# A change to a kernel

A Trainium2 kernel in raw Bass. Each change is traced through the code before it is run; then its result is given, and at the end why.

## The inputs

From the reference program:

~~~python
kernel_name = 'mk_gnn_resnorm_d2_gnn_r8_612c65'
~~~

The reference program's inputs, by name, type and shape:

~~~text
x: float32 [12500, 96]
src: int32 [400000]
dst: int32 [400000]
edge_attr_32: float32 [400000, 32]
L0_gnn_We: float32 [32, 96]
L0_gnn_be: float32 [96]
L0_gnn_W1: float32 [96, 96]
L0_gnn_b1: float32 [96]
L0_gnn_W2: float32 [96, 96]
L0_gnn_b2: float32 [96]
L0_gnn_gamma: float32 [96]
L0_gnn_beta: float32 [96]
~~~

## The kernel

This version passes the check below. Parts that the changes do not touch are left out, as marked.

~~~python
from contextlib import ExitStack
import concourse.bass as bass
from concourse import mybir
# ... lines 4 to 9 stand in the diff
P = 128
EPS = 1e-5
def gnn_kernel(nc, x, src, dst, ea, We, be, W1, b1, W2, b2, gamma, beta, out):
    N, F = x.shape
    E, D = ea.shape
    WINDOWS = -(-N // P)
    TAIL = N - (WINDOWS - 1) * P
    G = 5
    SUPER = G * P
    SUPERS = E // SUPER
    RING = 5
    TURNS = SUPERS // RING
    ROWS = SUPERS // RING
    assert E % (SUPER * RING) == 0 and ROWS <= P and 4 * D == P and F * G <= 512
    FD = F + 1
    GROUP = 4
    GROUPS = -(-WINDOWS // GROUP)
    GN = GROUP * P
# ... lines 28 to 33 stand in the diff
    assert SPAN % 4 == 0
    span_dram = nc.dram_tensor("span_scratch", (TURNS, SPAN), I32, kind="Internal").ap()
    with ExitStack() as ctx:
        def sb(name, shape, dt=F32):
            return ctx.enter_context(nc.sbuf_tensor(name, shape, dt))
        def sem(name):
            return ctx.enter_context(nc.semaphore(name))
        bank = [ctx.enter_context(nc.psum_tensor(f"bank{i}", [P, 512], F32)) for i in range(8)]
        eaT_ps = bank[0]
        seg_ps = [bank[3], bank[4]]
        emb_ps = [bank[1], bank[2]]
        ident = sb("ident", [P, P])
        node_i = sb("node_i", [P, P], I32)
# ... lines 47 to 58 stand in the diff
        span_w = sb("span_w", [ROWS, RING, 2], I32)
        span = sb("span", [1, TURNS * SPAN], I32)
        xs = sb("xs", [P, WINDOWS * F])
        agg = sb("agg", [P, WINDOWS * FD])
# ... lines 63 to 70 left out
        cols = sb("cols", [F, 4])
        idx = sb("idx", [P, RING * G], U32)
# ... lines 73 to 84 stand in the diff
        bnt = sb("bnt", [F, 1])
        lst = sb("lst", [P, GROUP, 6])
        lmv = sb("lmv", [P, GROUP, 2])
        lroot = sb("lroot", [P, GROUP])
# ... lines 89 to 96 stand in the diff
        s_w = sem("s_w")
        s_wz = sem("s_wz")
        s_xz = sem("s_xz")
        s_iota = sem("s_iota")
        s_const = sem("s_const")
        s_constf = sem("s_constf")
        s_flt = sem("s_flt")
        s_span = sem("s_span")
        s_spand = sem("s_spand")
# ... lines 106 to 111 stand in the diff
        gathered = [sem(f"gathered{s}") for s in range(RING)]
        rows_free = sem("rows_free")
# ... lines 114 to 118 left out
        hot_ready = sem("hot_ready")
        seg_done = sem("seg_done")
        acc_done = sem("acc_done")
# ... lines 122 to 130 left out
        m_2a = sem("m_2a")
# ... lines 132 to 142 left out
        s_g = sem("s_g")
# ... lines 144 to 146 left out
        def hold(eng, semaphore, value):
            eng.wait_ge(semaphore, value)
            eng.sem_inc(held, 1)
        def nodes(t):
            return t.rearrange("(w p) f -> p w f", p=P)
        @block.sync
# ... lines 153 to 158 stand in the diff
            sp.dma_start(be_all[:, :], be.rearrange("(a f) -> a f", a=1).to_broadcast([P, F])).then_inc(s_x, 16)
            sp.wait_ge(s_wz, 1)
            for j in range(4):
                sp.dma_start(We4[j * D:(j + 1) * D, j * F:(j + 1) * F], We).then_inc(s_w, 16)
            sp.dma_start(W1_sb[:, :], W1).then_inc(s_w, 16)
            sp.dma_start(W2_sb[:, :], W2).then_inc(s_w, 16)
            for j, t in enumerate((b1, b2, gamma, beta)):
                sp.dma_start(cols[:, j:j + 1], t.rearrange("(f a) -> f a", a=1)).then_inc(s_w, 16)
            sp.wait_ge(s_span, 5)
            own = span_w[:, :, :].rearrange("r k s -> r (k s)")
            sp.dma_start(span_dram[:, 0:2 * RING], own).then_inc(s_spand, 16)
            sp.dma_start(span_dram[0:TURNS - 1, 2 * RING:SPAN], own[1:ROWS, 0:2]).then_inc(s_spand, 16)
            sp.dma_start(span_dram[TURNS - 1:TURNS, 2 * RING:SPAN], own[0:1, 0:2]).then_inc(s_spand, 16)
            sp.wait_ge(s_spand, 48)
# ... lines 173 to 187 stand in the diff
            sp.wait_ge(s_out, 32)
        @block.gpsimd
        def _(pool):
            nc.gpsimd.memset(xs3[:, WINDOWS - 1, :], 0.0).then_inc(s_xz, 1)
            nc.gpsimd.memset(We4[:, :], 0.0).then_inc(s_wz, 1)
            nc.gpsimd.memset(ident[:, :], 0.0).then_inc(s_iota, 1)
# ... lines 194 to 209 stand in the diff
                                bass.IndirectOffsetOnAxis(ap=idx[:, s * G + g:s * G + g + 1], axis=0),
                            ).then_inc(gathered[s], 16)
        def spans(eng, t):
# ... lines 213 to 221 stand in the diff
                    if b:
                        pe.wait_ge(idx_taken, 2 * ((b - 1) * G + g + 1))
# ... lines 224 to 229 stand in the diff
                def products():
                    for g in range(G):
                        mm = nc.tensor.matmul(seg_ps[s % 2][:, 0:width], hot3[s][:, g, :], rhs(g),
                                              start=(g == 0), stop=(g == G - 1))
                    return mm
                pe.wait_ge(hot_ready, k + 1)
                pe.wait_ge(acc_done, k + (2 if s == 0 else 1))
                products().then_inc(seg_done, 1)
                first, last = span_s
                with pe.If(last > first):
                    with pe.Fori(first, last):
                        pe.wait_ge(more_hot, pe.snap(pe_more) + 1)
                        products().then_inc(more_seg, 1)
                        pe.reg_add(pe_more, pe_more, 1)
                        hold(pe, more_acc, pe.snap(pe_more) + 1)
            def embed(t, s):
# ... lines 246 to 249 left out
                nc.tensor.transpose(eaT_ps[0:D, P:2 * P], ea_sb[:, s, P:P + D], ident[:, :]).then_inc(ea_turned, 1)
                pe.wait_ge(eaT_taken, k + 2)
                pe.wait_ge(rows_free, k + (RING if s == 0 else RING - 1))
                nc.tensor.matmul(emb_ps[s % 2][:, 0:4 * F], eaT[:, 0:P], We4[:, :], start=True, stop=True)
                nc.tensor.matmul(emb_ps[s % 2][:, 4 * F:5 * F], eaT[0:D, P:2 * P], We4[0:D, 0:F],
# ... lines 255 to 272 stand in the diff
                c = nw * P
                pe.wait_ge(m_h, j + 1)
# ... lines 275 to 280 left out
                nc.tensor.matmul(bank[5][0:F, 0:c], W1_sb[:, :], hT[:, 0:c], start=True, stop=True).then_inc(m_1, 1)
                pe.wait_ge(m_1a, j + 2)
                pe.wait_ge(m_2a, j + 1)
                nc.tensor.matmul(bank[6][0:F, 0:c], W2_sb[:, :], hid[:, 0:c], start=True, stop=True).then_inc(m_2, 1)
# ... lines 285 to 287 left out
            def back(j, nw):
                pe.wait_ge(b_a, j + 1)
                pe.wait_ge(b_y, j + 1)
                for i in range(nw):
                    tr = nc.tensor.transpose(bank[4][:, i * F:(i + 1) * F], yT[:, i * P:(i + 1) * P], ident[0:F, 0:F])
                tr.then_inc(b_T, 1)
# ... lines 294 to 305 stand in the diff
                k = t * RING + s
                act.wait_ge(embedded, k + 1)
# ... lines 308 to 318 stand in the diff
                    elif not last:
# ... lines 320 to 326 stand in the diff
            nc.scalar.activation(root[:, :], deg[:, :], ACT.Sqrt).then_inc(s_dega, 1)
            def mlp(j, nw):
                c = nw * P
                act.wait_ge(m_1, j + 2)
                act.wait_ge(m_2, j + 1)
                nc.scalar.activation(hid[:, 0:c], bank[5][0:F, 0:c], ACT.Relu, bias=cols[:, 0:1]).then_inc(m_1a, 1)
                act.wait_ge(m_2, j + 2)
                nc.scalar.activation(h2T[:, bass.ds(j * GN, c)], bank[6][0:F, 0:c], ACT.Identity, bias=cols[:, 1:2]).then_inc(m_2a, 1)
            act.sem_inc(m_2, 1)
            act.wait_ge(s_w, 160)
            with act.Fori(0, GROUPS - 1) as j:
                mlp(j, GROUP)
# ... lines 339 to 341 left out
            act.sem_inc(b_T, 1)
            act.wait_ge(s_bn, 5)
            def scale(j, nw):
                c = nw * P
                act.wait_ge(b_T, j + 1)
                nc.scalar.activation(yT[:, 0:c], h2T[:, bass.ds(j * GN, c)], ACT.Relu, bias=bn[:, 3:4], scale=bn[:, 2:3]).then_inc(b_a, 1)
# ... lines 348 to 355 left out
            with act.Fori(0, GROUPS) as j:
                ln_root(j + GROUPS)
# ... lines 358 to 363 stand in the diff
            dve.sem_inc(more_acc, 1)
            dve.sem_inc(m_Tc, 1)
            dve.sem_inc(b_y, 1)
            nc.vector.memset(msg[:, :, :], 1.0).then_inc(s_constf, 1)
            nc.vector.memset(lmv[:, :, :], 1.0).then_inc(s_constf, 1)
            dve.wait_ge(s_raw, 32)
            for n in ("dst", "src"):
                nc.vector.tensor_copy(flt[n], raw[n]).then_inc(s_flt, 1)
            dve.wait_ge(s_flt, 1)
            d3 = flt["dst"].rearrange("r (k e) -> r k e", e=SUPER)
            nc.vector.tensor_reduce(span_f[:, :, 0], d3, AX_X, ALU.min).then_inc(s_span, 1)
            nc.vector.tensor_reduce(span_f[:, :, 1], d3, AX_X, ALU.max).then_inc(s_span, 1)
            dve.wait_ge(s_span, 2)
            nc.vector.tensor_scalar(span_f[:, :, :], span_f[:, :, :], float(N - 1), None, ALU.min).then_inc(s_span, 1)
            dve.wait_ge(s_span, 3)
# ... lines 379 to 391 stand in the diff
                    for i, v in enumerate((srcv, dstv)):
                        dve.wait_ge(idx_turned, 2 * (b * G + g + 1))
# ... lines 394 to 409 stand in the diff
                d = dst_all[:, bass.ds(t * (RING * G) + s * G, G)].unsqueeze(2).to_broadcast([P, G, P])
                return nc.vector.scalar_tensor_tensor(
                    out=hot3[s], in0=d, scalar=base[:, bass.ds(w, 1)],
                    in1=node[:, :].unsqueeze(1).to_broadcast([P, G, P]), op0=ALU.subtract, op1=ALU.is_equal)
            def accumulate(k, t, s, span_s, width):
                def add(w):
                    a = agg[:, bass.ds(w * FD, width)]
                    return nc.vector.tensor_tensor(a, a, seg_ps[s % 2][:, 0:width], ALU.add)
                first, last = span_s
                dve.wait_ge(seg_done, k + 1)
                dve.wait_ge(acc_done, k + 2)
                add(first).then_inc(acc_done, 1)
                with dve.If(last > first):
                    with dve.Fori(first, last) as w:
                        n = dve.snap(dve_more)
                        one_hot(t, s, w + 1).then_inc(more_hot, 1)
                        dve.wait_ge(more_seg, n + 1)
# ... lines 427 to 453 stand in the diff
            dve.wait_ge(s_dega, 1)
            nc.vector.reciprocal(dis[:, :], root[:, :]).then_inc(s_deg, 1)
            def mlp(j, nw):
                c = nw * P
                dve.wait_ge(m_T, j + 1)
                nc.vector.tensor_tensor(hs[:, 0:nw, :],
                                        agg[:, bass.ds(j * (GROUP * FD), nw * FD)].rearrange("p (w f) -> p w f", f=FD)[:, :, 0:F],
                                        xs[:, bass.ds(j * (GROUP * F), nw * F)].rearrange("p (w f) -> p w f", f=F),
                                        ALU.add).then_inc(m_h, 1)
                dve.wait_ge(m_T, j + 2)
                dve.wait_ge(m_1, j + 1)
                nc.vector.tensor_copy(hT[:, 0:c], bank[4][0:F, 0:c]).then_inc(m_Tc, 1)
            dve.sem_inc(m_1, 1)
            dve.sem_inc(m_T, 1)
# ... lines 468 to 470 left out
            for c in range(N // BN):
                dve.wait_ge(m_2a, 1 + min(GROUPS, -(-(c + 1) * BN // GN)))
# ... lines 473 to 478 left out
            nc.vector.tensor_tensor(bn[:, 2:3], bn[:, 1:2], cols[:, 2:3], ALU.mult).then_inc(s_bn, 1)
            dve.wait_ge(s_bn, 3)
            nc.vector.tensor_tensor(bnt[:, :], mv[:, 0:1], bn[:, 2:3], ALU.mult).then_inc(s_bn, 1)
# ... lines 482 to 503 left out
            def first_norm(j, nw):
# ... lines 505 to 507 left out
                nc.vector.tensor_tensor(xw, xw, bank[4][:, 0:nw * F], ALU.add).then_inc(b_y, 1)
# ... lines 509 to 511 left out
                nc.vector.tensor_tensor(av, xw.rearrange("p (w f) -> p w f", f=F),
                                        dis[:, bass.ds(w0, nw)].unsqueeze(2).to_broadcast([P, nw, F]),
                                        ALU.mult).then_inc(ln, 2)
            dve.sem_inc(ln, 1)
            dve.wait_ge(s_deg, 3)
            with dve.Fori(0, GROUPS - 1) as j:
                first_norm(j, GROUP)
            first_norm(GROUPS - 1, LAST)
            dve.wait_ge(ln, GROUPS * CH + 1)
# ... lines 521 to 545 stand in the diff
                    xw = xs[:, bass.ds((w0 + i) * F, F)]
                    st = nc.vector.scalar_tensor_tensor(out=xw, in0=agg[:, bass.ds((w0 + i) * FD, F)],
                                                        scalar=dis[:, bass.ds(w0 + i, 1)], in1=xw,
# ... lines 549 to 552 left out
                dve.sem_inc(ln, 2)
                dve.sem_inc(s_res, 1)
# ... lines 555 to 577 left out
~~~

## The check

Each version is built for the chip and then run in the instruction-level simulator with its race detector on. The run must end, and the outputs must be finite and agree with the reference within bounds. A version can fail by a data race, a semaphore race, a deadlock, NaN or inf, wrong values, a read of memory that it has not written, or a refusal by the build. The simulator fills memory that was never written with NaN and refuses most reads of bytes that still belong to an earlier tile. The race detector takes semaphore waits and drains, with what follows from them, as order. Queue order serves between TensorE's matmuls and transposes, except in the row-tile case below; on another engine it does not order a compute instruction's write after an earlier compute instruction's read, whatever the distance. It also counts as data races, when nothing orders them, two engines on one PSUM bank and 32-partition quadrant, reads included; two matmuls from different row tiles of one tiling mode into one bank and quadrant; and two Pool instructions in which different Q7 cores both read or both write the same 16 partitions, the cores being counted from each operand's start partition. A wait on an engine's compute instruction covers its earlier compute instructions. Most reads of SBUF or PSUM bytes last written under another tensor's name are refused, padding included.

## Change 1, to the kernel above

~~~diff
--- before.py
+++ after.py
@@ -4,6 +4,8 @@
 F32 = mybir.dt.float32
 I32 = mybir.dt.int32
 U32 = mybir.dt.uint32
+BF16 = mybir.dt.bfloat16
+F16 = mybir.dt.float16
 ALU = mybir.AluOpType
 ACT = mybir.ActivationFunctionType
 AX_X = mybir.AxisListType.X
@@ -28,6 +30,22 @@
     LAST = WINDOWS - (GROUPS - 1) * GROUP
     BN = 500
     assert N % BN == 0 and GROUPS % 2 == 1
+    DENSE = 25
+    SUBN = 4
+    SUBS = DENSE * P // SUBN
+    SUBW = WINDOWS * SUBN
+    HALF = SUBW // 2
+    PER = 2
+    BTURNS = SUBS // (PER * RING)
+    CHUNKS = E // P
+    PAIRS = -(-CHUNKS // 2)
+    CG = -(-(SUBS + 2) // P)
+    SUBT = 12
+    HOTS = 4
+    assert SUBS % (PER * RING) == 0 and BTURNS < TURNS - 1 and SUBW <= 508 and WINDOWS % 2 == 0
+    a_dram = nc.dram_tensor("counts_scratch", (P, 2, SUBS, HALF), F32, kind="Internal").ap()
+    cnt_dram = nc.dram_tensor("pairs_scratch", (CG * P,), I32, kind="Internal").ap()
+    x1_dram = nc.dram_tensor("x1_scratch", (WINDOWS * P, F), F32, kind="Internal").ap()
     xb_dram = nc.dram_tensor("xb_scratch", (WINDOWS * P, F), F32, kind="Internal").ap()
     g_dram = [nc.dram_tensor(f"g{h}_scratch", (WINDOWS * P, F), F32, kind="Internal").ap() for h in range(2)]
     SPAN = 2 * RING + 2
@@ -47,12 +65,45 @@
         node = sb("node", [P, P])
         base_i = sb("base_i", [P, WINDOWS], I32)
         base = sb("base", [P, WINDOWS])
+        sub_base = sb("sub_base", [P, SUBS])
+        key_i = sb("key_i", [P, SUBW], I32)
+        zero_b = sb("zero_b", [P, P], BF16)
+        pick = sb("pick", [P, P])
+        ones = sb("ones", [P, P])
+        thr_i = sb("thr_i", [P, CG], I32)
+        thr = sb("thr", [P, CG])
+        cnt_f = sb("cnt_f", [P, CG])
+        cnt_g = sb("cnt_g", [P, CG])
+        cnt_n = sb("cnt_n", [P, CG], I32)
+        pairs = sb("pairs", [1, BTURNS * SUBT], I32)
+        nxt_i = sb("nxt_i", [ROWS, 1], I32)
+        nxt = sb("nxt", [ROWS, 1])
+        checks = sb("checks", [ROWS, 4])
+        check2 = sb("check2", [ROWS, 2])
+        total = sb("total", [P, 2])
+        okay = sb("okay", [P, 1])
+        ctl_f = sb("ctl_f", [1, 8])
+        ctl = sb("ctl", [1, 4], I32)
         eps = sb("eps", [P, 1])
         wide = sb("wide", [P, 4 * RING * SUPER])
         raw = {n: wide[0:ROWS, i * RING * SUPER:(i + 1) * RING * SUPER].bitcast(I32) for i, n in enumerate(("src", "dst"))}
         flt = {n: wide[0:ROWS, (2 + i) * RING * SUPER:(3 + i) * RING * SUPER] for i, n in enumerate(("src", "dst"))}
         h2T = wide[0:F, 0:WINDOWS * P]
-        src_all = sb("src_all", [P, (SUPERS + RING) * G], U32)
+        C2 = 2 * PAIRS
+        src_c, dst_c = (wide[:, i * C2:(i + 1) * C2] for i in range(2))
+        src_ci, dst_ci = src_c.bitcast(I32), dst_c.bitcast(I32)
+        at = 2 * RING * SUPER
+        stage_a = wide[:, at:at + RING * PER * SUBW].rearrange("p (s h w c) -> p s h w c", s=RING, h=2, w=PER)
+        at += RING * PER * SUBW
+        key_hot = wide[:, at:at + HOTS * SUBW].bitcast(BF16)
+        at += HOTS * SUBW
+        low_hot = wide[:, at:at + HOTS * P].bitcast(BF16)
+        at += HOTS * P
+        key_no = wide[:, at:at + SUBW // 2].bitcast(F16)
+        assert at + SUBW // 2 <= 4 * RING * SUPER and 2 * C2 <= 2 * RING * SUPER
+        blocks = [wide[:, h * (P // SUBN) * HALF:(h + 1) * (P // SUBN) * HALF].rearrange("p (n v) -> p n v", v=WINDOWS // 2) for h in range(2)]
+        assert 2 * (P // SUBN) * HALF <= 4 * RING * SUPER
+        src_all = sb("src_all", [P, SUPERS * G], U32)
         dst_all = sb("dst_all", [P, SUPERS * G])
         span_f = sb("span_f", [ROWS, RING, 2])
         span_n = sb("span_n", [ROWS, RING, 2], I32)
@@ -73,12 +124,13 @@
         rows = sb("rows", [P, RING, G * F])
         ea_sb = sb("ea_sb", [P, RING, G * D])
         eaT = sb("eaT", [P, 2 * P])
-        msg = sb("msg", [P, RING, G * FD])
+        msg = sb("msg", [P, 3, G * FD])
         hot = sb("hot", [P, RING, SUPER])
-        hs = sb("hs", [P, GROUP, F])
-        yT = sb("yT", [F, GN])
-        hT = sb("hT", [F, GN])
-        hid = sb("hid", [F, GN])
+        flat = msg[:, :, :].rearrange("p s e -> p (s e)")
+        hs = flat[:, 0:GROUP * F].rearrange("p (w f) -> p w f", f=F)
+        hT, hid = (flat[0:F, GROUP * F + i * GN:GROUP * F + (i + 1) * GN] for i in range(2))
+        yT = hT
+        sub_i = ea_sb[:, :, :].rearrange("p s e -> p (s e)")[:, 0:SUBS].bitcast(I32)
         stats = sb("stats", [F, N // BN, 6])
         mv = sb("mv", [F, 2])
         bn = sb("bn", [F, 4])
@@ -89,8 +141,9 @@
         lrs = sb("lrs", [P, GROUP])
         agg3 = agg[:, :].rearrange("p (w f) -> p w f", f=FD)
         xs3 = xs[:, :].rearrange("p (w f) -> p w f", f=F)
-        msg3 = [msg[:, s, :].rearrange("p (g f) -> p g f", f=FD) for s in range(RING)]
+        msg3 = [msg[:, s, :].rearrange("p (g f) -> p g f", f=FD) for s in (0, 1, 0, 1, 2)]
         hot3 = [hot[:, s, :].rearrange("p (g n) -> p g n", n=P) for s in range(RING)]
+        last_dst = hot[:, :, :].rearrange("p s e -> p (s e)")
         stats2 = stats[:, :, :].rearrange("p n s -> p (n s)")
         s_raw = sem("s_raw")
         s_x = sem("s_x")
@@ -106,6 +159,29 @@
         s_xb = sem("s_xb")
         s_tab = sem("s_tab")
         s_zero = sem("s_zero")
+        s_cut = sem("s_cut")
+        s_key = sem("s_key")
+        s_nxt = sem("s_nxt")
+        s_chk = sem("s_chk")
+        s_tot = sem("s_tot")
+        s_ctl = sem("s_ctl")
+        s_ctlf = sem("s_ctlf")
+        s_cnt = sem("s_cnt")
+        s_cntp = sem("s_cntp")
+        s_cntd = sem("s_cntd")
+        flat_turned = sem("flat_turned")
+        flat_taken = sem("flat_taken")
+        pair_hot = sem("pair_hot")
+        pair_used = sem("pair_used")
+        sub_done = sem("sub_done")
+        sub_out = sem("sub_out")
+        stored = [sem(f"stored{s}") for s in range(RING)]
+        block_in = [sem(f"block_in{h}") for h in range(2)]
+        block_used = [sem(f"block_used{h}") for h in range(2)]
+        dense_done = sem("dense_done")
+        dense_acc = sem("dense_acc")
+        s_x1 = sem("s_x1")
+        s_gc = sem("s_gc")
         idx_turned = sem("idx_turned")
         idx_taken = sem("idx_taken")
         held = sem("held")
@@ -153,6 +229,9 @@
         def _(sp):
             for n, t in (("src", src), ("dst", dst)):
                 sp.dma_start(raw[n], t.rearrange("(r e) -> r e", r=ROWS)).then_inc(s_raw, 16)
+            sp.dma_start(nxt_i[0:ROWS - 1, :], dst[RING * SUPER:].rearrange("(r e) -> r e", e=RING * SUPER)[:, 0:1],
+                         allow_slow_non_contiguous=True).then_inc(s_nxt, 16)
+            sp.dma_start(nxt_i[ROWS - 1:ROWS, :], dst[E - 1:E].rearrange("(a e) -> a e", a=1)).then_inc(s_nxt, 16)
             sp.wait_ge(s_xz, 1)
             sp.dma_start(xs3[:, 0:WINDOWS - 1, :], nodes(x[0:N - TAIL, :])).then_inc(s_x, 16)
             sp.dma_start(xs3[0:TAIL, WINDOWS - 1, :], x[N - TAIL:N, :]).then_inc(s_x, 16)
@@ -173,15 +252,41 @@
             sp.dma_start(span[:, :], span_dram.rearrange("(a r) s -> a (r s)", a=1)).then_inc(s_spand, 16)
             sp.wait_ge(s_xb, 1)
             sp.dma_start(nodes(xb_dram), agg3[:, :, 0:F]).then_inc(s_tab, 16)
+            sp.wait_ge(s_cnt, CG + 3)
+            sp.dma_start(cnt_dram.rearrange("(p c) -> p c", p=P), cnt_n[:, :]).then_inc(s_cntd, 16)
+            sp.wait_ge(s_cntd, 16)
+            by_turn = pairs[:, :].rearrange("a (t n) -> a t n", n=SUBT)
+            TN = PER * RING
+            sp.dma_start(by_turn[:, :, 0:TN], cnt_dram[0:SUBS].rearrange("(a t n) -> a t n", a=1, n=TN)).then_inc(s_cntd, 16)
+            sp.dma_start(by_turn[:, 0:BTURNS - 1, TN:SUBT], cnt_dram[TN:SUBS].rearrange("(a t n) -> a t n", a=1, n=TN)[:, :, 0:2]).then_inc(s_cntd, 16)
+            sp.dma_start(by_turn[:, BTURNS - 1, TN:SUBT], cnt_dram[SUBS:SUBS + 2].rearrange("(a n) -> a n", a=1)).then_inc(s_cntd, 16)
             ea_v = ea.rearrange("(k p g) d -> k p (g d)", p=P, g=G)
             with sp.Fori(0, TURNS) as t:
                 for s in range(RING):
                     sp.wait_ge(ea_turned, t * RING + s + 1)
                     sp.dma_start(ea_sb[:, s, :], ea_v[bass.ds(t * RING + s, 1), :, :].rearrange("k p e -> (k p) e")
                                  ).then_inc(ea_in[s], 16)
+            sp.wait_ge(s_g, 1)
+            sp.dma_start(nodes(g_dram[0]), agg3[:, :, 0:F]).then_inc(s_tab, 16)
+            sp.dma_start(nodes(x1_dram), xs3).then_inc(s_x1, 16)
+            sp.wait_ge(s_ctl, 1)
+            dense_n = sp.value_load(ctl[0:1, 2:3], min_val=0, max_val=DENSE)
+            for s in range(RING):
+                sp.wait_ge(stored[s], 16 * (BTURNS + 1))
             for h in range(2):
-                sp.wait_ge(s_g, h + 1)
-                sp.dma_start(nodes(g_dram[h]), agg3[:, :, 0:F]).then_inc(s_tab, 16)
+                if h == 1:
+                    sp.wait_ge(s_g, 2)
+                    sp.dma_start(nodes(g_dram[1]), agg3[:, :, 0:F]).then_inc(s_tab, 16)
+                with sp.If(dense_n > 0):
+                    with sp.Fori(0, dense_n) as w:
+                        for i in range(2):
+                            hold(sp, block_used[i], w + dense_n * h + 1)
+                            sp.dma_start(blocks[i].rearrange("p n v -> p (n v)"),
+                                         a_dram[:, i, bass.ds(w * (P // SUBN), P // SUBN), :].rearrange("p u c -> p (u c)")
+                                         ).then_inc(block_in[i], 16)
+            hold(sp, dense_acc, dense_n * 2 + 1)
+            sp.wait_ge(s_gc, 2)
+            sp.dma_start(xs3, nodes(x1_dram)).then_inc(s_x1, 16)
             sp.wait_ge(s_res, GROUPS)
             sp.dma_start(nodes(out[0:N - TAIL, :]), xs3[:, 0:WINDOWS - 1, :]).then_inc(s_out, 16)
             sp.dma_start(out[N - TAIL:N, :], xs3[0:TAIL, WINDOWS - 1, :]).then_inc(s_out, 16)
@@ -194,16 +299,27 @@
             nc.gpsimd.memset(eps[:, :], EPS).then_inc(s_const, 1)
             nc.gpsimd.iota(node_i[:, :], pattern=[[1, P]], base=0, channel_multiplier=0).then_inc(s_const, 1)
             nc.gpsimd.iota(base_i[:, :], pattern=[[P, WINDOWS]], base=0, channel_multiplier=0).then_inc(s_const, 1)
-            pool.wait_ge(s_iota, 1)
+            nc.gpsimd.iota(sub_i[:, :], pattern=[[1024, SUBS]], base=0, channel_multiplier=0).then_inc(s_const, 1)
+            nc.gpsimd.iota(thr_i[:, :], pattern=[[SUBN, CG]], base=0, channel_multiplier=SUBN * CG).then_inc(s_const, 1)
+            nc.gpsimd.iota(key_i[:, :], pattern=[[1, SUBW]], base=0, channel_multiplier=0).then_inc(s_const, 1)
+            nc.gpsimd.memset(ones[:, :], 1.0).then_inc(s_const, 1)
+            nc.gpsimd.memset(pick[:, :], 0.0).then_inc(s_iota, 1)
+            nc.gpsimd.memset(zero_b[:, :], 0.0).then_inc(s_const, 1)
+            pool.wait_ge(s_iota, 2)
+            nc.gpsimd.affine_select(out=pick[:, :], in_=pick[:, :], compare_op=ALU.not_equal, fill=1.0, base=-(P - 1),
+                                    pattern=[[0, P]], channel_multiplier=1).then_inc(s_const, 1)
             nc.gpsimd.affine_select(out=ident[:, :], in_=ident[:, :], compare_op=ALU.not_equal, fill=1.0, base=0,
                                     pattern=[[-1, P]], channel_multiplier=1).then_inc(s_const, 1)
-            pool.wait_ge(idx_taken, 2 * RING * G + 2)
+            pool.wait_ge(idx_taken, 2 * RING * G + 1)
+            pool.wait_ge(s_ctl, 1)
+            hop_turns = pool.value_load(ctl[0:1, 1:2], min_val=2, max_val=TURNS)
             for p in range(3):
                 table = [xb_dram, *g_dram][p]
                 pool.wait_ge(s_tab, 16 * (p + 1))
-                with pool.Fori(0, TURNS) as t:
+                before = 0 if p == 0 else hop_turns * ((p - 1) * RING) + SUPERS
+                with pool.Fori(0, TURNS if p == 0 else hop_turns) as t:
                     for s in range(RING):
-                        hold(pool, rows_free, t * RING + (p * SUPERS + s + 1))
+                        hold(pool, rows_free, t * RING + before + (s + 1))
                         for g in range(G):
                             pool.indirect_dma_start(
                                 rows[:, s, g * F:(g + 1) * F], None, table,
@@ -213,9 +329,20 @@
             _, v = nc.values_load_multi_w_load_instructions(
                 span[0:1, bass.ds(t * SPAN, SPAN)], engines=[eng.engine], min_val=0, max_val=WINDOWS - 1)
             return [(v[2 * i], v[2 * i + 1]) for i in range(RING + 1)]
+        def sub_pairs(eng, t):
+            _, v = nc.values_load_multi_w_load_instructions(
+                pairs[0:1, bass.ds(t * SUBT, SUBT)], engines=[eng.engine], min_val=0, max_val=PAIRS - 1)
+            return [(v[i], v[i + 1]) for i in range(PER * RING)]
+        def control(eng):
+            eng.wait_ge(s_ctl, 1)
+            lim = [(0, TURNS - 2), (2, TURNS), (0, DENSE), (0, DENSE)]
+            return [eng.value_load(ctl[0:1, i:i + 1], min_val=a, max_val=b) for i, (a, b) in enumerate(lim)]
+        def turn_of(eng, register, turn, most=TURNS - 1):
+            eng.reg_mov(register, turn)
+            return eng.snap(register, min_val=0, max_val=most)
         @block.tensor
         def _(pe):
-            pe.wait_ge(s_const, 4)
+            pe.wait_ge(s_const, 10)
             pe.wait_ge(s_flt, 2)
             for b in range(RING):
                 for g in range(G):
@@ -224,6 +351,20 @@
                     for i, n in enumerate(("src", "dst")):
                         v = flt[n][:, b * SUPER:(b + 1) * SUPER].rearrange("r (q g) -> r g q", g=G)[:, g, :]
                         nc.tensor.transpose(bank[g][:, i * P:i * P + ROWS], v, ident[0:ROWS, 0:ROWS]).then_inc(idx_turned, 1)
+            for c in range(RING * G):
+                if c >= 3:
+                    pe.wait_ge(flat_taken, 2 * (c - 2))
+                for i, n in enumerate(("src", "dst")):
+                    nc.tensor.transpose(bank[5 + c % 3][:, i * P:i * P + ROWS], flt[n][:, c * P:(c + 1) * P],
+                                        ident[0:ROWS, 0:ROWS]).then_inc(flat_turned, 1)
+            pe.wait_ge(s_chk, 7)
+            pe.wait_ge(idx_taken, 2 * RING * G)
+            nc.tensor.matmul(bank[0][:, 0:2], ones[0:ROWS, :], check2[:, :], start=True, stop=True).then_inc(s_tot, 1)
+            pe.wait_ge(s_key, 1)
+            for i in range(4):
+                n = min(512, PAIRS - 1 - i * 512)
+                v = last_dst[:, 0:2 * (PAIRS - 1)].rearrange("p (j b) -> p j b", b=2)[:, i * 512:i * 512 + n, 1]
+                nc.tensor.matmul(bank[1 + i][:, 0:n], pick[:, :], v, start=True, stop=True).then_inc(s_cntp, 1)
             pe_more = pe.alloc_register("pe_more")
             pe.reg_mov(pe_more, 0)
             def segment(k, s, span_s, rhs, width):
@@ -255,18 +396,42 @@
                                  start=True, stop=True).then_inc(embedded, 1)
             pe.wait_ge(s_w, 160)
             pe.wait_ge(s_spand, 64)
-            pe.wait_ge(idx_taken, 2 * RING * G)
+            pe.wait_ge(s_cnt, CG)
+            pe.wait_ge(s_cntd, 64)
             embed(0, 0)
-            def turn(t, last):
+            pe_pair = pe.alloc_register("pe_pair")
+            pe.reg_mov(pe_pair, 0)
+            def count(t, i, first, last):
+                to = bank[5 + i % 2]
+                pe.wait_ge(sub_out, t * (PER * RING) + (i + 1))
+                nc.tensor.matmul(to[:, 511:512], zero_b[:, :], zero_b[:, 0:1], start=True, stop=False, skip_group_check=True)
+                with pe.Fori(first, last + 1):
+                    n = pe.snap(pe_pair)
+                    pe.wait_ge(pair_hot, n + 1)
+                    for c in range(2):
+                        at = (n % HOTS) * 2 + c
+                        mm = nc.tensor.matmul(to[:, 0:SUBW], low_hot[:, bass.ds(at * P, P)], key_hot[:, bass.ds(at * SUBW, SUBW)],
+                                              start=False, stop=False, skip_group_check=True)
+                    mm.then_inc(pair_used, 1)
+                    pe.reg_add(pe_pair, pe_pair, 1)
+                nc.tensor.matmul(to[:, 511:512], zero_b[:, :], zero_b[:, 0:1], start=False, stop=True,
+                                 skip_group_check=True).then_inc(sub_done, 1)
+            def turn(t, last, counts=False):
                 sp_t = spans(pe, t)
+                su_t = sub_pairs(pe, t) if counts else None
                 for s in range(RING):
                     if s < RING - 1:
                         embed(t, s + 1)
                     elif not last:
                         embed(t + 1, 0)
+                    if counts:
+                        for i in range(PER * s, PER * (s + 1)):
+                            count(t, i, *su_t[i])
                     pe.wait_ge(relu_done, t * RING + s + 1)
                     segment(t * RING + s, s, sp_t[s], lambda g: msg3[s][:, g, :], FD)
-            with pe.Fori(0, TURNS - 1) as t:
+            with pe.Fori(0, BTURNS) as t:
+                turn(t, False, True)
+            with pe.Fori(BTURNS, TURNS - 1) as t:
                 turn(t, False)
             turn(TURNS - 1, True)
             def mlp(j, nw):
@@ -294,12 +459,42 @@
             with pe.Fori(0, GROUPS - 1) as j:
                 back(j, GROUP)
             back(GROUPS - 1, LAST)
+            first_turn, hop_turns, dense_n, dense_t = control(pe)
+            pe_turn = pe.alloc_register("pe_turn")
+            hold(pe, s_cut, 1)
             for h in range(2):
-                with pe.Fori(0, TURNS) as t:
-                    sp_t = spans(pe, t)
+                def dense_part(w, lo, hi):
+                    for v in range(lo, hi):
+                        half, i = divmod(v, WINDOWS // 2)
+                        if v == 0:
+                            pe.wait_ge(dense_acc, w + dense_n * h + 1)
+                        if i == 0:
+                            pe.wait_ge(block_in[half], (w + dense_n * h) * 16 + 16)
+                        mm = nc.tensor.matmul(bank[5][:, 0:F], blocks[half][:, :, i],
+                                              xs3[:, v, :], start=(v == 0), stop=(v == WINDOWS - 1))
+                        if i == WINDOWS // 2 - 1:
+                            mm.then_inc(block_used[half], 1)
+                    if hi == WINDOWS:
+                        nc.tensor.matmul(bank[5][:, 511:512], zero_b[:, :], zero_b[:, 0:1], start=False, stop=True,
+                                         skip_group_check=True).then_inc(dense_done, 1)
+                def hop_turn(t, dense):
+                    sp_t = spans(pe, turn_of(pe, pe_turn, t + first_turn))
                     for s in range(RING):
-                        pe.wait_ge(gathered[s], t * (16 * G) + 16 * G * ((h + 1) * TURNS + 1))
-                        segment(t * RING + ((h + 1) * SUPERS + s), s, sp_t[s], lambda g: rows[:, s, g * F:(g + 1) * F], F)
+                        if dense:
+                            n = -(-WINDOWS // RING)
+                            dense_part(t, n * s, min(n * (s + 1), WINDOWS))
+                        pe.wait_ge(gathered[s], (t + hop_turns * h) * (16 * G) + 16 * G * (TURNS + 1))
+                        segment((t + hop_turns * h) * RING + (SUPERS + s), s, sp_t[s], lambda g: rows[:, s, g * F:(g + 1) * F], F)
+                pe.wait_ge(s_gc, h + 1)
+                with pe.If(dense_t > 0):
+                    with pe.Fori(0, dense_t) as t:
+                        hop_turn(t, True)
+                with pe.If(hop_turns > dense_t):
+                    with pe.Fori(dense_t, hop_turns) as t:
+                        hop_turn(t, False)
+                with pe.If(dense_n > dense_t):
+                    with pe.Fori(dense_t, dense_n) as w:
+                        dense_part(w, 0, WINDOWS)
         @block.scalar
         def _(act):
             def take(t, s):
@@ -308,11 +503,29 @@
                 act.wait_ge(ea_turned, k + RING + 1)
                 nc.scalar.copy(eaT[:, 0:P], eaT_ps[:, 0:P])
                 nc.scalar.copy(eaT[0:D, P:2 * P], eaT_ps[0:D, P:2 * P]).then_inc(eaT_taken, 1)
+            for c in range(RING * G):
+                act.wait_ge(flat_turned, 2 * (c + 1))
+                if c == 0:
+                    act.wait_ge(s_flt, 2)
+                for i, v in enumerate((src_ci, dst_ci)):
+                    to = v[:, 0:CHUNKS].rearrange("q (r c) -> q c r", c=RING * G)[:, c, :]
+                    nc.scalar.copy(to, bank[5 + c % 3][:, i * P:i * P + ROWS]).then_inc(flat_taken, 1)
             act.sem_inc(eaT_taken, 1)
+            act.sem_inc(sub_out, 2)
+            for s in range(RING):
+                act.sem_inc(stored[s], 16)
             act.sem_inc(m_1a, 1)
             act.sem_inc(m_2a, 1)
             take(0, 0)
-            def turn(t, last):
+            def take_counts(t, s):
+                hold(act, stored[s], t * 16 + 16)
+                for i in range(PER):
+                    act.wait_ge(sub_done, t * (PER * RING) + (PER * s + i + 1))
+                    nc.scalar.copy(stage_a[:, s, :, i, :].rearrange("p h (d v) -> p h d v", d=SUBN),
+                                   bank[5 + i % 2][:, 0:SUBW].rearrange("p (d h v) -> p h d v", d=SUBN, h=2)).then_inc(sub_out, 1)
+                act.wait_ge(sub_out, t * (PER * RING) + (PER * (s + 1) + 2))
+                act.dma_start(a_dram[:, :, bass.ds(t * (PER * RING) + PER * s, PER), :], stage_a[:, s, :, :, :]).then_inc(stored[s], 16)
+            def turn(t, last, counts=False):
                 for s in range(RING):
                     if s < RING - 1:
                         take(t, s + 1)
@@ -320,7 +533,11 @@
                         take(t + 1, 0)
                     act.wait_ge(rows_free, t * RING + (RING + s + 1))
                     nc.scalar.activation(msg3[s][:, :, 0:F], msg3[s][:, :, 0:F], ACT.Relu).then_inc(relu_done, 1)
-            with act.Fori(0, TURNS - 1) as t:
+                    if counts:
+                        take_counts(t, s)
+            with act.Fori(0, BTURNS) as t:
+                turn(t, False, True)
+            with act.Fori(BTURNS, TURNS - 1) as t:
                 turn(t, False)
             turn(TURNS - 1, True)
             act.wait_ge(s_deg, 1)
@@ -358,6 +575,10 @@
         @block.vector
         def _(dve):
             dve.sem_inc(rows_free, RING)
+            dve.sem_inc(pair_used, HOTS)
+            dve.sem_inc(block_used[0], 1)
+            dve.sem_inc(block_used[1], 1)
+            dve.sem_inc(dense_acc, 1)
             dve.sem_inc(ea_turned, RING)
             dve.sem_inc(embedded, 1)
             dve.sem_inc(acc_done, 2)
@@ -379,13 +600,28 @@
             nc.vector.tensor_copy(span_n[:, :, :], span_f[:, :, :]).then_inc(s_span, 1)
             dve.wait_ge(s_span, 4)
             nc.vector.tensor_scalar(span_w[:, :, :], span_n[:, :, :], 7, None, ALU.arith_shift_right).then_inc(s_span, 1)
+            d = flt["dst"]
+            W = RING * SUPER
+            dve.wait_ge(s_nxt, 32)
+            nc.vector.tensor_copy(nxt[:, :], nxt_i[:, :]).then_inc(s_chk, 1)
+            dve.wait_ge(s_flt, 2)
+            nc.vector.tensor_tensor(agg[0:ROWS, 0:W - 1], d[:, 0:W - 1], d[:, 1:W], ALU.is_gt).then_inc(s_chk, 1)
+            dve.wait_ge(s_chk, 2)
+            nc.vector.tensor_reduce(checks[:, 0:1], agg[0:ROWS, 0:W - 1], AX_X, ALU.max).then_inc(s_chk, 1)
+            nc.vector.tensor_tensor(checks[:, 1:2], d[:, W - 1:W], nxt[:, :], ALU.is_gt).then_inc(s_chk, 1)
+            nc.vector.tensor_reduce(checks[:, 2:3], span_f[:, :, 1], AX_X, ALU.max).then_inc(s_chk, 1)
+            dve.wait_ge(s_chk, 5)
+            nc.vector.tensor_tensor(check2[:, 0:1], checks[:, 0:1], checks[:, 1:2], ALU.add).then_inc(s_chk, 1)
+            nc.vector.tensor_scalar(check2[:, 1:2], checks[:, 2:3], float(DENSE * P), None, ALU.is_lt).then_inc(s_chk, 1)
             dve.wait_ge(s_x, 48)
             nc.vector.tensor_tensor(agg3[:, :, 0:F], xs3, be_all[:, :].unsqueeze(1).to_broadcast([P, WINDOWS, F]),
                                     ALU.add).then_inc(s_xb, 1)
-            dve.wait_ge(s_const, 4)
+            dve.wait_ge(s_const, 10)
             nc.vector.tensor_copy(node[:, :], node_i[:, :]).then_inc(s_constf, 1)
             nc.vector.tensor_copy(base[:, :], base_i[:, :]).then_inc(s_constf, 1)
-            srcv = src_all[:, 0:SUPERS * G].rearrange("q (r c) -> q c r", c=RING * G)
+            nc.vector.tensor_copy(thr[:, :], thr_i[:, :]).then_inc(s_constf, 1)
+            nc.vector.tensor_copy(sub_base[:, :], sub_i[:, :]).then_inc(s_constf, 1)
+            srcv = src_all[:, :].rearrange("q (r c) -> q c r", c=RING * G)
             dstv = dst_all[:, :].rearrange("q (r c) -> q c r", c=RING * G)
             for b in range(RING):
                 for g in range(G):
@@ -394,16 +630,84 @@
                         nc.vector.tensor_copy(v[:, b * G + g, :],
                                               bank[g][:, i * P:i * P + ROWS]).then_inc(idx_taken, 1)
             dve.wait_ge(idx_taken, 2 * RING * G)
-            for to in (idx[:, :], src_all[:, SUPERS * G:]):
-                nc.vector.tensor_copy(to, src_all[:, 0:RING * G]).then_inc(idx_taken, 1)
+            nc.vector.tensor_copy(idx[:, :], src_all[:, 0:RING * G]).then_inc(idx_taken, 1)
+            dve.wait_ge(s_tot, 1)
+            nc.vector.tensor_copy(total[:, :], bank[0][:, 0:2]).then_inc(s_ctlf, 1)
+            dve.wait_ge(s_ctlf, 1)
+            nc.vector.tensor_scalar(okay[:, :], total[:, 0:1], 0.0, None, ALU.is_equal).then_inc(s_ctlf, 1)
+            nc.vector.tensor_scalar(ctl_f[:, 4:5], total[0:1, 1:2], float(TURNS - 2), None, ALU.min).then_inc(s_ctlf, 1)
+            dve.wait_ge(s_ctlf, 3)
+            nc.vector.tensor_tensor(ctl_f[:, 0:1], ctl_f[:, 4:5], okay[0:1, :], ALU.mult).then_inc(s_ctlf, 1)
+            nc.vector.tensor_scalar(ctl_f[:, 2:3], okay[0:1, :], float(DENSE), None, ALU.mult).then_inc(s_ctlf, 1)
+            dve.wait_ge(s_ctlf, 5)
+            nc.vector.tensor_scalar(ctl_f[:, 1:2], ctl_f[:, 0:1], -1.0, float(TURNS), ALU.mult, ALU.add).then_inc(s_ctlf, 1)
+            dve.wait_ge(s_ctlf, 6)
+            nc.vector.tensor_tensor(ctl_f[:, 3:4], ctl_f[:, 1:2], ctl_f[:, 2:3], ALU.min).then_inc(s_ctlf, 1)
+            dve.wait_ge(s_ctlf, 7)
+            nc.vector.tensor_copy(ctl[:, :], ctl_f[:, 0:4]).then_inc(s_ctl, 1)
             dve.wait_ge(s_tab, 16)
+            dve.wait_ge(flat_taken, 2 * RING * G)
+            tmp = [agg[:, i * C2:i * C2 + CHUNKS] for i in range(3)]
+            tmi = [v.bitcast(I32) for v in tmp]
+            sc, dc = src_ci[:, 0:CHUNKS], dst_ci[:, 0:CHUNKS]
+            nc.vector.tensor_copy(last_dst[:, 0:CHUNKS], dc).then_inc(s_key, 1)
+            dve.wait_ge(s_key, 1)
+            nc.vector.tensor_scalar(tmi[0], sc, 7, None, ALU.arith_shift_right).then_inc(s_key, 1)
+            nc.vector.tensor_scalar(tmi[1], sc, P - 1, None, ALU.bitwise_and).then_inc(s_key, 1)
+            dve.wait_ge(s_key, 3)
+            nc.vector.tensor_copy(src_c[:, 0:CHUNKS], tmi[1]).then_inc(s_key, 1)
+            dve.wait_ge(s_cntp, 4)
+            nc.vector.tensor_scalar(tmi[2], dc, SUBN - 1, None, ALU.bitwise_and).then_inc(s_key, 1)
+            dve.wait_ge(s_key, 5)
+            nc.vector.tensor_scalar(tmi[1], dc, 2, 10, ALU.arith_shift_right, ALU.logical_shift_left).then_inc(s_key, 1)
+            dve.wait_ge(s_key, 6)
+            nc.vector.tensor_tensor(dst_c[:, 0:CHUNKS], tmi[0], tmi[1], ALU.add).then_inc(s_key, 1)
+            dve.wait_ge(s_key, 7)
+            nc.vector.scalar_tensor_tensor(out=dst_c[:, 0:CHUNKS], in0=tmi[2], scalar=float(WINDOWS), in1=dst_c[:, 0:CHUNKS],
+                                           op0=ALU.mult, op1=ALU.add).then_inc(s_key, 1)
+            nc.vector.memset(src_c[:, CHUNKS:], 0.0).then_inc(s_key, 1)
+            nc.vector.memset(dst_c[:, CHUNKS:], -1.0).then_inc(s_key, 1)
+            nc.vector.tensor_copy(key_no, key_i[:, :]).then_inc(s_key, 1)
+            dve.wait_ge(s_key, 11)
+            for i in range(4):
+                n = min(512, PAIRS - 1 - i * 512)
+                nc.vector.tensor_copy(agg[:, i * 512:i * 512 + n], bank[1 + i][:, 0:n]).then_inc(s_zero, 1)
+            dve.wait_ge(s_constf, 6)
+            dve.wait_ge(s_zero, 4)
+            for c in range(CG):
+                if c >= 2:
+                    dve.wait_ge(s_cnt, c - 1)
+                spare = 2048 * (1 + c % 2)
+                nc.vector.tensor_scalar(agg[:, spare:spare + PAIRS - 1], agg[:, 0:PAIRS - 1], thr[:, c:c + 1], None,
+                                        ALU.is_lt, ALU.add, accum_out=cnt_f[:, c:c + 1]).then_inc(s_cnt, 1)
+            dve.wait_ge(s_cnt, CG)
+            nc.vector.tensor_scalar(cnt_g[:, :], cnt_f[:, :], okay[:, :], None, ALU.mult).then_inc(s_cnt, 1)
+            dve.wait_ge(s_cnt, CG + 1)
+            nc.vector.tensor_copy(cnt_n[:, :], cnt_g[:, :]).then_inc(s_cnt, 2)
             nc.vector.memset(agg[:, :], 0.0).then_inc(s_zero, 1)
             dve.wait_ge(s_spand, 64)
-            dve.wait_ge(s_constf, 4)
-            dve.wait_ge(s_zero, 1)
-            dve.wait_ge(idx_taken, 2 * RING * G + 2)
+            dve.wait_ge(s_zero, 5)
+            dve.wait_ge(idx_taken, 2 * RING * G + 1)
+            dve.wait_ge(s_cntd, 64)
+            first_turn, hop_turns, dense_n, dense_t = control(dve)
+            dve_turn = dve.alloc_register("dve_turn")
+            dve_win = dve.alloc_register("dve_win")
+            dve_after = dve.alloc_register("dve_after")
             def stage(t, s):
-                return nc.vector.tensor_copy(idx[:, s * G:(s + 1) * G], src_all[:, bass.ds(t * (RING * G) + (RING + s) * G, G)])
+                return nc.vector.tensor_copy(idx[:, s * G:(s + 1) * G], src_all[:, bass.ds(t * (RING * G) + s * G, G)])
+            dve_pair = dve.alloc_register("dve_pair")
+            dve.reg_mov(dve_pair, 0)
+            def pair_rows(w, first, last):
+                with dve.Fori(first, last + 1) as j:
+                    n = dve.snap(dve_pair)
+                    dve.wait_ge(pair_used, n + 1)
+                    for c in range(2):
+                        at = (n % HOTS) * 2 + c
+                        nc.vector.tensor_scalar(low_hot[:, bass.ds(at * P, P)], key_no[:, 0:P], src_c[:, bass.ds(j * 2 + c, 1)], None, ALU.is_equal)
+                        th = nc.vector.tensor_scalar(key_hot[:, bass.ds(at * SUBW, SUBW)], key_no, sub_base[:, bass.ds(w, 1)],
+                                                     dst_c[:, bass.ds(j * 2 + c, 1)], ALU.add, ALU.is_equal)
+                    th.then_inc(pair_hot, 1)
+                    dve.reg_add(dve_pair, dve_pair, 1)
             dve_more = dve.alloc_register("dve_more")
             dve.reg_mov(dve_more, 0)
             def one_hot(t, s, w):
@@ -427,27 +731,36 @@
                         add(w + 1).then_inc(more_acc, 1)
                         dve.reg_add(dve_more, dve_more, 1)
                         hold(dve, more_acc, n + 2)
-            def combine(t, s):
+            def combine(t, s, after=None):
                 dve.wait_ge(gathered[s], t * (16 * G) + 16 * G)
-                stage(t, s)
+                stage(t + 1 if after is None else after, s)
                 dve.wait_ge(embedded, t * RING + (s + 2))
                 nc.vector.tensor_tensor(msg3[s][:, :, 0:F], rows[:, s, :].rearrange("p (g f) -> p g f", f=F),
                                         emb_ps[s % 2][:, 0:G * F].rearrange("p (g f) -> p g f", f=F),
                                         ALU.add).then_inc(rows_free, 1)
             one_hot(0, 0, spans(dve, 0)[0][0]).then_inc(hot_ready, 1)
             combine(0, 0)
-            def turn(t, last):
+            def turn(t, last, counts=False, final=False):
                 sp_t = spans(dve, t)
+                su_t = sub_pairs(dve, t) if counts else None
                 for s in range(RING):
                     if s < RING - 1 or not last:
                         tn, sn = (t, s + 1) if s < RING - 1 else (t + 1, 0)
                         one_hot(tn, sn, sp_t[s + 1][0]).then_inc(hot_ready, 1)
-                        combine(tn, sn)
+                        if counts:
+                            for i in range(PER * s, PER * (s + 1)):
+                                pair_rows(t * (PER * RING) + i, *su_t[i])
+                        combine(tn, sn, first_turn if last or (final and s == RING - 1) else None)
                     accumulate(t * RING + s, t, s, sp_t[s], FD)
-            with dve.Fori(0, TURNS - 1) as t:
+            with dve.Fori(0, BTURNS) as t:
+                turn(t, False, counts=True)
+            with dve.Fori(BTURNS, TURNS - 2) as t:
                 turn(t, False)
+            turn(TURNS - 2, False, final=True)
             turn(TURNS - 1, True)
             dve.wait_ge(acc_done, SUPERS + 2)
+            nc.vector.tensor_scalar(span[:, :], span[:, :], ctl_f[:, 2:3], None, ALU.max).then_inc(s_cut, 1)
+            dve.wait_ge(s_cut, 1)
             nc.vector.tensor_scalar(deg[:, :], agg3[:, :, F], 1.0, None, ALU.add).then_inc(s_deg, 1)
             dve.wait_ge(s_deg, 1)
             nc.vector.reciprocal(inv[:, :], deg[:, :]).then_inc(s_deg, 1)
@@ -521,25 +834,52 @@
             dve.sem_inc(s_g, 1)
             for h in range(2):
                 dve.wait_ge(s_tab, 16 * (h + 2))
-                def hop_turn(t, last):
-                    sp_t = spans(dve, t)
+                dve.wait_ge(s_x1, 16)
+                nc.vector.tensor_copy(xs3, agg3[:, :, 0:F]).then_inc(s_gc, 1)
+                def add_dense(w):
+                    a = agg[:, bass.ds(turn_of(dve, dve_win, w, DENSE - 1) * FD, F)]
+                    dve.wait_ge(dense_done, w + dense_n * h + 1)
+                    nc.vector.tensor_tensor(a, a, bank[5][:, 0:F], ALU.add).then_inc(dense_acc, 1)
+                def hop_turn(t, dense=False, last=False):
+                    to = turn_of(dve, dve_turn, t + first_turn)
+                    if not last:
+                        after = turn_of(dve, dve_after, t + first_turn + 1)
+                    sp_t = spans(dve, to)
                     for s in range(RING):
                         if s < RING - 1 or not last:
-                            tn, sn = (t, s + 1) if s < RING - 1 else (t + 1, 0)
+                            tn, sn = (to, s + 1) if s < RING - 1 else (after, 0)
                             one_hot(tn, sn, sp_t[s + 1][0]).then_inc(hot_ready, 1)
-                        dve.wait_ge(gathered[s], t * (16 * G) + 16 * G * ((h + 1) * TURNS + 1))
-                        accumulate(t * RING + ((h + 1) * SUPERS + s), t, s, sp_t[s], F)
-                        stage(t, s).then_inc(rows_free, 1)
-                one_hot(0, 0, spans(dve, 0)[0][0]).then_inc(hot_ready, 1)
-                with dve.Fori(0, TURNS - 1) as t:
-                    hop_turn(t, False)
-                hop_turn(TURNS - 1, True)
-                dve.wait_ge(acc_done, (h + 2) * SUPERS + 2)
+                        dve.wait_ge(gathered[s], (t + hop_turns * h) * (16 * G) + 16 * G * (TURNS + 1))
+                        accumulate((t + hop_turns * h) * RING + (SUPERS + s), to, s, sp_t[s], F)
+                        stage(first_turn if last else after, s).then_inc(rows_free, 1)
+                    if dense:
+                        add_dense(t)
+                one_hot(first_turn, 0, spans(dve, first_turn)[0][0]).then_inc(hot_ready, 1)
+                with dve.If(dense_t > 0):
+                    with dve.If(hop_turns > dense_t):
+                        with dve.Fori(0, dense_t) as t:
+                            hop_turn(t, dense=True)
+                    with dve.Else():
+                        with dve.Fori(0, hop_turns - 1) as t:
+                            hop_turn(t, dense=True)
+                with dve.If(hop_turns > dense_t + 1):
+                    with dve.Fori(dense_t, hop_turns - 1) as t:
+                        hop_turn(t)
+                with dve.If(hop_turns > dense_t):
+                    hop_turn(hop_turns - 1, last=True)
+                with dve.Else():
+                    hop_turn(hop_turns - 1, dense=True, last=True)
+                with dve.If(dense_n > dense_t):
+                    with dve.Fori(dense_t, dense_n) as w:
+                        add_dense(w)
+                        hold(dve, dense_acc, w + dense_n * h + 2)
+                hold(dve, acc_done, (hop_turns * (h + 1)) * RING + (SUPERS + 2))
                 if h == 0:
                     nc.vector.tensor_tensor(agg3[:, :, 0:F], agg3[:, :, 0:F],
                                             inv[:, :].unsqueeze(2).to_broadcast([P, WINDOWS, F]),
                                             ALU.mult).then_inc(s_g, 1)
                     dve.wait_ge(s_g, 2)
+            dve.wait_ge(s_x1, 32)
             def second_norm(j, nw):
                 w0 = j * GROUP
                 for i in range(nw):
~~~

### Trace

1. The hunks, in order.
 - Constants: DENSE=25, SUBN=4, SUBS=800, BTURNS=80, PAIRS, CG; DRAM `a_dram`, `cnt_dram`, `x1_dram`.
 - SBUF: new small tensors. `wide` gains the views `src_c`, `dst_c`, `stage_a`, `key_hot`, `low_hot`, `key_no` and `blocks`. `msg` shrinks to 3 slots, with `hs`, `hT`, `hid`, `yT` inside it; `sub_i` lies in `ea_sb`, `last_dst` in `hot`.
 - Semaphores: about 23 new ones, `stored[s]`, `sub_out`, `block_in` and `dense_acc` among them.
 - SP: `nxt_i` loads, pair table, x1 save and restore, block loads.
 - Pool: more iotas and memsets, `hop_turns`.
 - PE: flat transposes (banks 5 to 7), `count` (banks 5 and 6), dense matmuls (bank 5).
 - ACT: flat copies, `take_counts` with a DMA.
 - DVE: checks, control values, keys, `pair_rows`, cut spans, `add_dense`.

2. Sizes. `min(512, PAIRS - 1 - i * 512)` must be positive at i=3, so PAIRS > 1537. `tmp[2]` ends at 2*C2+CHUNKS, at least 9220 columns of `agg` (WINDOWS*FD). `F * G <= 512` gives FD <= 103, so WINDOWS >= 90. N=12500, E=400000, F=96 meets every assert: WINDOWS 98, TURNS 125, PAIRS 1563, SUBW 392, HALF 196. These serve as sample numbers. `wide` has 12800 columns: `stage_a` 6400 to 10320, `key_hot` to 11888, `low_hot` to 12400, `key_no` to 12596. The assert holds. The removed tensors and the `msg` cut free about 11.6 KB, and the new ones take about 10.1 KB, so total space does not grow.

3. Constants. `s_const` increments: eps, node_i, base_i, sub_i, thr_i, key_i, ones, zero_b, two affine_selects = 10, matching `wait_ge(s_const, 10)`. `s_constf`: two memsets plus four copies = 6, matching. Can the first `ea_sb` load overwrite `sub_i` before DVE copies it? `ea_turned` starts at 5, but SP first passes `wait_ge(s_cnt, CG + 3)`, and DVE reaches those increments after `wait_ge(s_constf, 6)`. This closes.

4. Flat transposes. ACT writes `src_ci`/`dst_ci` over `raw` after `wait_ge(s_flt, 2)`, so the reads of `raw` are over. Bank 5+c%3 is reused at c=3 after `flat_taken` 2, at c=24 after 44, always the copies of c-3. DVE writes `key_no` over `flt` only after `flat_taken` 50, which follows the PE reads. `last_dst` is read by PE before `s_cntp` 4, which DVE awaits before any `one_hot`. PE embeds into banks 0 to 2 after `s_cnt` CG, behind DVE's reads. No hazard there.

5. Pair table. `s_cnt` ends at CG+1+2 = CG+3. Element p*CG+c counts pair ends below 4*(p*CG+c), so entries w and w+1 bound subwindow w inclusively; the maximum is PAIRS-1, within the load bound. `cnt_dram[TN:SUBS]` has 790 elements, 79 rows = BTURNS-1. `s_cntd` 16, then 48 more, then waits for 64: unambiguous.

6. Counting, t=0. `sub_out` starts at 2; count 0 needs 1, count 1 needs 2, count 2 needs 3, meaning copy 0 is done, so banks 5 and 6 alternate safely. At t=79, i=9 the wait is 800 = 2+798, copies through i=7 (same bank). The start matmul on column 511 clears the bank's bits as the Trainium skill's PSUM page describes, and later matmuls overwrite then add. ACT `take_counts(s)` needs only counts 2s and 2s+1, for which PE needs copies taken at s-1. DVE `pair_rows` precedes `combine(s+1)`, whose `embedded` PE issued before counting. No cycle appears.

7. `msg3` slots (0,1,0,1,2): `combine(t,2)` runs in step s=1, after `accumulate` of s=0 awaited `seg_done`. `combine(t+1,0)` follows the accumulate of s=2. Both reuses are ordered.

8. `stage_a` lifetime. Who orders its reads? ACT issues `act.dma_start(a_dram[...], stage_a[:, s, :, :, :]).then_inc(stored[s], 16)`. Reuse waits `hold(act, stored[s], t * 16 + 16)`: t=0 needs 16 (the preload), t=1 needs 32, t=79 needs 1280 = preload plus 79 DMAs, t=0 to 78. The DMA of t=79 raises `stored[s]` to 1296. The only wait for 1296 is SP's `sp.wait_ge(stored[s], 16 * (BTURNS + 1))`, placed after `sp.wait_ge(s_g, 1)`.

9. What writes those bytes between? `h2T = wide[0:F, 0:WINDOWS * P]` covers columns 0 to 12544 (at least 11520 for any allowed WINDOWS). ACT's `mlp` writes `h2T[:, bass.ds(j * GN, c)]`; j=12 covers 6144 to 6656 and meets `stage_a` slot 0 (6400 to 7184), and j=13 to 20 cover the rest. Partitions 0 to F-1 are shared.

10. Does any chain order the t=79 DMAs before that write? ACT's waits from then on are `ea_turned`, `embedded`, `rows_free` through turns 80 to 124, then `s_deg`, `s_w`, `m_1`, `m_2`. PE and DVE feed these, except `s_w`, which SP's early loads raise, and neither PE nor DVE waits on `stored` anywhere. `stored` is new, so every use stands in the diff. SP's wait comes after `s_g`, which DVE raises after `first_norm`, later than all `h2T` writes. Issue by the same ACT queue gives nothing: the DMA page of the Trainium skill names the full completion semaphore as the ordering. Forty-five turns of distance make an actual overlap unlikely, but the detector counts waits, not time. All five slots' final reads stay unordered against the `h2T` writes.

11. Remaining places. Cut spans: DVE rewrites `span` after `acc_done`, PE waits `s_cut`. Hop counters: pool's `before` is SUPERS, then SUPERS+5*hop_turns, matching `rows_free`. `blocks` overwrites `wide` after `s_g` 1 and the `stored` waits, hence after the `h2T` reads. `xs3` is overwritten after `s_x1` 16 and restored after `dense_acc` 2*dense_n+1 and `s_gc` 2. Bank 5 in dense work alternates by `dense_done`/`dense_acc`. Strided `blocks[half][:, :, i]` pairs src rows with dst columns in `stage_a`'s layout. These hold.

12. Weighing. One fault was found: the last `stage_a` DMA reads (turn 79) against ACT's `h2T` writes, with no wait between. It is present on every schedule, since no semaphore path exists, and no earlier deadlock or build refusal was found. The forecast is a data race reported in SBUF.

Verdict before the run: it fails with a data race (chance of passing: 10 in 100).

### Result

The version failed with a data race.

~~~text
RaceCondition: Single-core race (core 0)
WRITE(wide) without proper synchronization with prior op READ(wide) that updates stored0 to 1296, but this WRITE only waited on stored0 >= 1280. The prior op is SDMA packets on HWDGE queue of Activation (qActDynamicHW) engines 0,1,2,3,4,5,6,7,8,9,10,11,12,13,14,15 (#395 on engine 0).
Prior Instruction I-4532 : ACT DMACopy out=[dt.float32@counts_scratch_set:R[Activation_tmp_4530][[156800, 256], [1, 1], [1, 392]], R64[Activation_bcreg1_lo:Activation_bcreg1_hi]] in=[dt.float32@wide_set+6400:[[12800, 128], [392, 2], [1, 392]], R64[Activation_bcreg1_lo:Activation_bcreg1_hi]] queue=qActDynamicHW mode=Copy oob_is_err=True cce_op=AluOpType.bypass single_packet=False ant_dge_precooked=False  update:S[stored0]+=16
Current Instruction I-4757 : ACT Activation out=[dt.float32@wide_set:R[Activation_tmp_4755][[12800, 96], [1, 512]]] in=[dt.float32@bank6_set:[[512, 96], [1, 512]], dt.float32@cols_set+1:[[4, 96], [1, 1]], 1, 0] func=ActivationFunctionType.Identity  update:S[m_2a]++1
~~~

## Trying a fix

Steps 8 to 10 found this fault. The reader is I-4532, the `stage_a` DMA that raises `stored0` to 1296; the writer is I-4757, the `h2T` Identity activation, covered only to 1280. ACT must await 1296 on all five `stored` semaphores before `mlp`.

~~~diff
--- before.py
+++ after.py
@@ -552,4 +552,6 @@
             act.sem_inc(m_2, 1)
             act.wait_ge(s_w, 160)
+            for s in range(RING):
+                act.wait_ge(stored[s], 16 * (BTURNS + 1))
             with act.Fori(0, GROUPS - 1) as j:
                 mlp(j, GROUP)
~~~

Each `stored[s]` ends at 16 + 80 * 16 = 1296, so the five waits cover every last read of `stage_a` before any `h2T` write. The DMAs were issued by ACT turns earlier and depend on nothing later, so no deadlock can arise. No semaphore or space is added. The remaining risk is a second fault in the hop or dense part, which this race stopped the run from reaching; the trace's other steps make it the smaller likelihood. Chance of passing: 80 in 100.

The patched version passed the check.

The run confirms that the five waits close the race and that no other fault stops the check; the patched version was not run on a chip. The patch cures the fault: each slot's last DMA now completes before any `h2T` write. It gives up only the freedom of those DMAs to overlap `mlp`.

## Why change 1 failed

The deciding rule, from the check's message and the Trainium skill's DMA page, is that a wait for its full completion increment shows a DMA done; issue from the same ACT queue does not order a later ACT write after its read. Before the change, `h2T` shared `wide` only with `raw` and `flt`. A chip guarantees no order either, but turns 80 to 124 lie between, so actual harm is unlikely and was not run.

The trace in hindsight. The forecast was right, and by the right cause. Steps 8 to 10 decided it, and their numbers recount.

Step 1 is loose in "about 23 new ones": there are 23 new names, but `stored` holds 5 and `block_in` and `block_used` 2 each, so 29 semaphores.

The message confirms part of the sample shapes of step 2: 96 partitions give F=96, and 156800 = 800 * 196 gives HALF 196, hence WINDOWS 98. Row 12800 is the fixed width of `wide`. The message does not show E, so TURNS 125 and the 45 turns rest on the sample numbers. It shows the race for slot 0 only; slots 1 to 4 follow by the same arithmetic.

The pass of the patched version shows, for the simulator and the inputs it ran, no fault at the other places that steps 3 to 7 and 11 closed. The trace named no second fault.

To carry over. When a change places a DMA staging ring in memory that a later phase overwrites, check that the overwrite is ordered after the last DMA's completion on every slot, as by a wait for its full count: the in-loop reuse wait stops one DMA short, and a wait on another engine serves too, but only if the write is ordered after it.
